# Packing the dense head into four row quarters across all partitions, with bias matmuls, permuted rows and cheaper remainder and broadcast setup

A Trainium2 kernel in raw Bass, reviewed for correctness before it was run.

## The reference

~~~python
import numpy as np
import jax
import jax.numpy as jnp
def _softmax(x, axis=-1):
    return jax.nn.softmax(x, axis=axis)
def _gelu(x):
    return jax.nn.gelu(x, approximate=True)
def _silu(x):
    return jax.nn.silu(x)
def _sigmoid(x):
    return jax.nn.sigmoid(x)
def _layernorm(x, axis=-1, eps=1e-05):
    m = jnp.mean(x, axis=axis, keepdims=True)
    v = jnp.var(x, axis=axis, keepdims=True)
    return (x - m) / jnp.sqrt(v + eps)
def _scatter_add(tgt, idx, src, axis=0):
    return tgt.at[idx].add(src)
def _segment_sum(src, seg, n):
    return jax.ops.segment_sum(src, seg, n)
kernel_name = 'mk_rec_standalone_d1_rec_r8_93072a'
def setup_inputs(seed: int=0):
    np.random.seed(seed)
    _w = jnp.asarray
    def _rec_inputs():
        import jax
        import jax.numpy as jnp
        _rk = jax.random.key(seed)
        r_us = jax.random.bernoulli(jax.random.fold_in(_rk, 1), 0.5044, (1024, 1)).astype(jnp.float32)
        r_them = jax.random.bernoulli(jax.random.fold_in(_rk, 2), 0.4956, (1024, 1)).astype(jnp.float32)
        r_w_in = jax.random.bernoulli(jax.random.fold_in(_rk, 3), 0.0007304, (1024, 5128)).astype(jnp.float32)
        r_b_in = jax.random.bernoulli(jax.random.fold_in(_rk, 4), 0.0007336, (1024, 5128)).astype(jnp.float32)
        return (r_us, r_them, r_w_in, r_b_in)
    r_us, r_them, r_w_in, r_b_in = _rec_inputs()
    def _L0_rec_setup():
        import jax, jax.numpy as jnp
        import numpy as np
        INPUTS = 5128
        L1, L2, L3 = (128, 32, 32)
        B = 512
        ACTIVE_P = 30.0 / INPUTS
        key = jax.random.key(seed)
        ks = jax.random.split(key, 10)
        us = jax.random.randint(ks[0], (B, 1), 0, 2).astype(jnp.float32)
        them = 1.0 - us
        def sparse_feats(k):
            k1, k2 = jax.random.split(k)
            mask = jax.random.bernoulli(k1, ACTIVE_P, (B, INPUTS))
            return mask.astype(jnp.float32)
        w_in = sparse_feats(ks[1])
        b_in = sparse_feats(ks[2])
        s = 0.02
        W_ft = jax.random.normal(ks[3], (INPUTS, L1), dtype=jnp.float32) * s
        b_ft = jax.random.normal(ks[4], (L1,), dtype=jnp.float32) * s
        W1 = jax.random.normal(ks[5], (2 * L1, L2), dtype=jnp.float32) * s
        b1 = jax.random.normal(ks[6], (L2,), dtype=jnp.float32) * s
        W2 = jax.random.normal(ks[7], (L2, L3), dtype=jnp.float32) * s
        b2 = jax.random.normal(ks[8], (L3,), dtype=jnp.float32) * s
        Wo = jax.random.normal(ks[9], (L3, 1), dtype=jnp.float32) * s
        bo = jnp.zeros((1,), dtype=jnp.float32)
        return {'us': us, 'them': them, 'w_in': w_in, 'b_in': b_in, 'W_ft': W_ft, 'b_ft': b_ft, 'W1': W1, 'b1': b1, 'W2': W2, 'b2': b2, 'Wo': Wo, 'bo': bo}
    _L0_rec_all = _L0_rec_setup()
    _L0_rec_in = {k: v for k, v in _L0_rec_all.items() if k in ('W_ft', 'b_ft', 'W1', 'b1', 'W2', 'b2', 'Wo', 'bo')}
    del _L0_rec_all
    return {'r_us': r_us, 'r_them': r_them, 'r_w_in': r_w_in, 'r_b_in': r_b_in, 'L0_rec_W_ft': _L0_rec_in['W_ft'], 'L0_rec_b_ft': _L0_rec_in['b_ft'], 'L0_rec_W1': _L0_rec_in['W1'], 'L0_rec_b1': _L0_rec_in['b1'], 'L0_rec_W2': _L0_rec_in['W2'], 'L0_rec_b2': _L0_rec_in['b2'], 'L0_rec_Wo': _L0_rec_in['Wo'], 'L0_rec_bo': _L0_rec_in['bo']}
def reference(r_us, r_them, r_w_in, r_b_in, L0_rec_W_ft, L0_rec_b_ft, L0_rec_W1, L0_rec_b1, L0_rec_W2, L0_rec_b2, L0_rec_Wo, L0_rec_bo):
    import jax
    import jax.numpy as jnp
    def _L0_rec_ref(us, them, w_in, b_in, W_ft, b_ft, W1, b1, W2, b2, Wo, bo):
        import jax, jax.numpy as jnp
        import numpy as np
        INPUTS = 5128
        L1, L2, L3 = (128, 32, 32)
        B = 512
        ACTIVE_P = 30.0 / INPUTS
        w = w_in @ W_ft + b_ft
        b = b_in @ W_ft + b_ft
        l0 = us * jnp.concatenate([w, b], axis=1) + them * jnp.concatenate([b, w], axis=1)
        l0 = jnp.clip(l0, 0.0, 1.0)
        l1 = jnp.clip(l0 @ W1 + b1, 0.0, 1.0)
        l2 = jnp.clip(l1 @ W2 + b2, 0.0, 1.0)
        return l2 @ Wo + bo
    y = _L0_rec_ref(r_us, r_them, r_w_in, r_b_in, L0_rec_W_ft, L0_rec_b_ft, L0_rec_W1, L0_rec_b1, L0_rec_W2, L0_rec_b2, L0_rec_Wo, L0_rec_bo)
    return y
_drawn_inputs = setup_inputs
def setup_inputs(seed=0):
    import zlib
    import numpy as np
    out = dict(_drawn_inputs(seed))
    spreads = {}
    factors = {}
    for name, (base, spread) in spreads.items():
        noise = np.random.default_rng([zlib.crc32(name.encode()), seed]).standard_normal(out[name].shape)
        drawn = base * np.exp(spread * noise) if base else spread * noise
        out[name] = jnp.asarray(drawn.astype(out[name].dtype))
    for name, factor in factors.items():
        out[name] = (out[name] * factor).astype(out[name].dtype)
    return out
~~~

## The kernel before

This version passed the check below.

~~~python
from contextlib import ExitStack
import concourse.bass as bass
from concourse import mybir
F32 = mybir.dt.float32
BF16 = mybir.dt.bfloat16
U16 = mybir.dt.uint16
I32 = mybir.dt.int32
ALU = mybir.AluOpType
ACT = mybir.ActivationFunctionType
AX_X = mybir.AxisListType.X
P = 128
ROWS = 1024
FEATS = 5128
L1, L2, L3 = 128, 32, 32
ROUNDS = 4
GR = ROWS // ROUNDS
GC = 2 * GR
T = 4
SLOTS = FEATS // (P * T)
TILES = SLOTS * T
REM = FEATS - TILES * P
FULL = ROUNDS - 1
HALVES = 2
HR, HC, HT = GR // HALVES, GC // HALVES, T * HALVES
HSLOTS = SLOTS // HALVES
PIECES = 4
PT = HT // PIECES
GROUPS = FULL + HALVES
PART = 32
PARTS = 3
STREAMING, GENERAL = 0, 1
LOW_SUMS = ROUNDS * SLOTS + PIECES
def upper(ap):
    return ap.bitcast(BF16)[..., 1::2]
def lower(ap):
    return ap.bitcast(U16)[..., 0::2]
def build(nc, x_main, x_last, x_rem, w_main, w_rem, b_ft, us, them, W1, b1, W2, b2, Wo, bo, out):
    with ExitStack() as ctx:
        def sb(name, shape, dt=F32):
            return ctx.enter_context(nc.sbuf_tensor(name, shape, dt))
        def sem(name):
            return ctx.enter_context(nc.semaphore(name))
        x_ring = sb("x_ring", [P, SLOTS, T * GC])
        x_full = x_ring[:, :, :].rearrange("p s (t n) -> p s t n", t=T)
        x_half = x_ring[:, :, :].rearrange("p s (t n) -> p s t n", t=HT)
        w_sb = sb("w_sb", [P, TILES, L1])
        w_rest = sb("w_rest", [P, TILES, L1])
        w_low = sb("w_low", [P, TILES, L1], BF16)
        xr_sb = sb("xr_sb", [PARTS * PART, ROUNDS * GC])
        wr_sb = sb("wr_sb", [PARTS * PART, L1])
        wr_rest = sb("wr_rest", [PARTS * PART, L1])
        wr_parts = sb("wr_parts", [PARTS * PART, L1], BF16)
        low_sums = sb("low_sums", [P, LOW_SUMS])
        low_copy = sb("low_copy", [P, 2, T * GC], BF16)
        low_max = sb("low_max", [P, 1])
        ones_col = sb("ones_col", [P, 1])
        redo = sb("redo", [1, 1], I32)
        ut_row = sb("ut_row", [1, 2, ROWS])
        ones_row = sb("ones_row", [1, GR])
        ut = sb("ut", [P, 2, ROWS])
        w1_sb = sb("w1_sb", [P, 2, L2])
        b1_sb = sb("b1_sb", [1, L2])
        w2_sb = sb("w2_sb", [P, L3])
        wo_sb = sb("wo_sb", [P, 1])
        by_them = sb("by_them", [P, 2, GR])
        mixed = sb("mixed", [P, 2, GR])
        l0 = sb("l0", [P, 2, GR])
        l1 = sb("l1", [P, GR])
        l2 = sb("l2", [P, GR])
        y_sb = sb("y_sb", [1, ROWS])
        ft = ctx.enter_context(nc.psum_tensor("ft", [P, ROUNDS, GC], F32))
        bc = ctx.enter_context(nc.psum_tensor("bc", [P, 4, 512], F32))
        by_us = bc[:, 3, 0:GC].rearrange("p (s r) -> p s r", s=2)
        low_total = bc[0:1, 2, GR:GR + 1]
        x_landed = [sem(f"x_landed{c}") for c in range(SLOTS)]
        piece_landed = [sem(f"piece_landed{k}") for k in range(PIECES)]
        slot_used = [sem(f"slot_used{c}") for c in range(SLOTS)]
        slot_checked = [sem(f"slot_checked{c}") for c in range(SLOTS)]
        w_landed = [sem(f"w_landed{c}") for c in range(SLOTS)]
        piece_checked = sem("piece_checked")
        rem_checked = sem("rem_checked")
        w_rested = sem("w_rested")
        w_split = sem("w_split")
        wr_step = sem("wr_step")
        filled = sem("filled")
        rem_landed = sem("rem_landed")
        ut_landed = sem("ut_landed")
        head_landed = sem("head_landed")
        ones_set = sem("ones_set")
        ut_spread = sem("ut_spread")
        ut_copied = sem("ut_copied")
        mix_step = sem("mix_step")
        l0_ready = sem("l0_ready")
        h1_done = sem("h1_done")
        l1_ready = sem("l1_ready")
        h2_done = sem("h2_done")
        l2_ready = sem("l2_ready")
        hy_done = sem("hy_done")
        y_ready = sem("y_ready")
        out_stored = sem("out_stored")
        low_maxed = sem("low_maxed")
        low_totalled = sem("low_totalled")
        redo_known = sem("redo_known")
        def half_bank(h):
            return ft[:, (FULL + h) % ROUNDS, 0:HC]
        block = ctx.enter_context(nc.Block())
        @block.sync
        def _(sp):
            def load_last_round(r, path):
                for c in range(SLOTS):
                    sp.wait_ge(slot_used[c], r)
                    if path == STREAMING:
                        sp.wait_ge(slot_checked[c], r)
                    if c < SLOTS - 1:
                        sp.dma_start(x_half[:, c], x_last[c]).then_inc(x_landed[c], 16)
                for k in range(PIECES):
                    sp.dma_start(x_half[:, SLOTS - 1, PT * k:PT * k + PT],
                                 x_last[SLOTS - 1, :, PT * k:PT * k + PT]).then_inc(piece_landed[k], 16)
            for c in range(SLOTS):
                sp.dma_start(w_sb[:, T * c:T * c + T], w_main[c]).then_inc(w_landed[c], 16)
                sp.dma_start(x_full[:, c], x_main[0, c]).then_inc(x_landed[c], 16)
            with sp.Fori(1, FULL) as r:
                for c in range(SLOTS):
                    sp.wait_ge(slot_used[c], r)
                    sp.wait_ge(slot_checked[c], r)
                    sp.dma_start(x_full[:, c], x_main[r, c]).then_inc(x_landed[c], 16)
            load_last_round(FULL, STREAMING)
            sp.wait_ge(y_ready, GROUPS)
            sp.dma_start(out, y_sb[:, :]).then_inc(out_stored, 16)
            sp.wait_ge(redo_known, 1)
            general = sp.value_load(redo[:, :], min_val=0, max_val=1)
            sp.wait_ge(out_stored, 16)
            with sp.If(general != 0):
                with sp.Fori(ROUNDS, ROUNDS + FULL) as r:
                    for c in range(SLOTS):
                        sp.wait_ge(slot_used[c], r)
                        sp.dma_start(x_full[:, c], x_main[r - ROUNDS, c]).then_inc(x_landed[c], 16)
                load_last_round(ROUNDS + FULL, GENERAL)
                sp.wait_ge(y_ready, 2 * GROUPS)
                sp.dma_start(out, y_sb[:, :]).then_inc(out_stored, 16)
                sp.wait_ge(out_stored, 32)
        @block.gpsimd
        def _(pool):
            nc.gpsimd.memset(xr_sb[:], 1.0).then_inc(filled, 1)
            nc.gpsimd.memset(wr_sb[:], 0.0).then_inc(filled, 1)
            nc.gpsimd.memset(w2_sb[:], 0.0).then_inc(filled, 1)
            nc.gpsimd.memset(wo_sb[:], 0.0).then_inc(filled, 1)
        @block.scalar
        def _(act):
            act.dma_start(ut_row[:, 0], us).then_inc(ut_landed, 16)
            act.dma_start(ut_row[:, 1], them).then_inc(ut_landed, 16)
            act.wait_ge(filled, 4)
            for k in range(0, PARTS * PART, PART):
                act.dma_start(xr_sb[k:k + REM, :], x_rem).then_inc(rem_landed, 16)
                act.dma_start(wr_sb[k:k + REM, :], w_rem).then_inc(rem_landed, 16)
                act.dma_start(wr_sb[k + REM:k + REM + 1, :], b_ft).then_inc(rem_landed, 16)
            for dst, src in ((w1_sb[:], W1), (b1_sb[:], b1), (w2_sb[0:L2], W2), (w2_sb[L2:L2 + 1], b2),
                             (wo_sb[0:L3], Wo), (wo_sb[L3:L3 + 1], bo)):
                act.dma_start(dst, src).then_inc(head_landed, 16)
            for h in range(4):
                act.wait_ge(ut_spread, h + 1)
                nc.scalar.copy(ut[:, h // 2, 512 * (h % 2):512 * (h % 2) + 512], bc[:, h]).then_inc(ut_copied, 1)
            def sum_low(r, c, first):
                act.wait_ge(x_landed[c], 16 * (r + 1))
                if c >= 2:
                    act.wait_ge(slot_checked[c - 2], r + 1)
                elif not first:
                    act.wait_ge(slot_checked[c - 2], r)
                nc.scalar.activation(low_copy[:, c % 2], lower(x_ring[:, c]), ACT.Copy,
                                     accum_out=low_sums[:, bass.ds(r * SLOTS + c, 1)]).then_inc(slot_checked[c], 1)
            for c in range(SLOTS):
                sum_low(0, c, True)
            act.wait_ge(rem_landed, 16 * 3 * PARTS)
            act.wait_ge(ones_set, 4)
            act.wait_ge(slot_checked[SLOTS - 2], 1)
            nc.scalar.activation(low_copy[0:REM, 0], lower(xr_sb[0:REM, :]), ACT.Copy,
                                 accum_out=low_sums[0:REM, LOW_SUMS - 1:]).then_inc(rem_checked, 1)
            act.wait_ge(rem_checked, 1)
            with act.Fori(1, FULL) as r:
                for c in range(SLOTS):
                    sum_low(r, c, False)
            for c in range(SLOTS - 1):
                sum_low(FULL, c, False)
            for k in range(PIECES):
                act.wait_ge(piece_landed[k], 16)
                if k >= 2:
                    act.wait_ge(piece_checked, k - 1)
                else:
                    act.wait_ge(slot_checked[SLOTS - 3 + k], ROUNDS)
                nc.scalar.activation(low_copy[:, (SLOTS - 1 + k) % 2, 0:PT * HC],
                                     lower(x_ring[:, SLOTS - 1, PT * HC * k:PT * HC * (k + 1)]), ACT.Copy,
                                     accum_out=low_sums[:, FULL * SLOTS + SLOTS - 1 + k:FULL * SLOTS + SLOTS + k]
                                     ).then_inc(piece_checked, 1)
        @block.tensor
        def _(pe):
            def add_parts(bank, x, n, w0, start, stop, split=None):
                for t in range(n):
                    nc.tensor.matmul(bank, upper(w_sb[:, w0 + t]), upper(x[:, t]), start=start and t == 0, stop=False)
                if split is not None:
                    pe.wait_ge(w_split, split)
                for t in range(n):
                    nc.tensor.matmul(bank, upper(w_rest[:, w0 + t]), upper(x[:, t]), start=False, stop=False)
                    last = nc.tensor.matmul(bank, w_low[:, w0 + t], upper(x[:, t]), start=False,
                                            stop=stop and t == n - 1)
                return last
            def add_whole(bank, x, n, w0, start, stop):
                for t in range(n):
                    last = nc.tensor.matmul(bank, w_sb[:, w0 + t], x[:, t], start=start and t == 0,
                                            stop=stop and t == n - 1)
                return last
            def add_rem(bank, col, n, path):
                if path == STREAMING:
                    nc.tensor.matmul(bank, wr_parts[:, :], upper(xr_sb[:, bass.ds(col, n)]), start=False, stop=False)
                else:
                    nc.tensor.matmul(bank, wr_sb[0:PART, :], xr_sb[0:PART, bass.ds(col, n)], start=False, stop=False)
            def head_step(i, s, n):
                if i == 0:
                    nc.tensor.matmul(bc[0:L2, 0, 0:n], b1_sb[:, :], ones_row[:, 0:n], start=True, stop=False)
                    pe.wait_ge(l0_ready, s + 1)
                    nc.tensor.matmul(bc[0:L2, 0, 0:n], w1_sb[:, 0], l0[:, 0, 0:n], start=False, stop=False)
                    nc.tensor.matmul(bc[0:L2, 0, 0:n], w1_sb[:, 1], l0[:, 1, 0:n], start=False,
                                     stop=True).then_inc(h1_done, 1)
                if i == 1:
                    pe.wait_ge(l1_ready, s + 1)
                    nc.tensor.matmul(bc[0:L3, 1, 0:n], w2_sb[:, :], l1[:, 0:n], start=True,
                                     stop=True).then_inc(h2_done, 1)
                if i == 2:
                    pe.wait_ge(l2_ready, s + 1)
                    nc.tensor.matmul(bc[0:1, 2, 0:n], wo_sb[:, :], l2[:, 0:n], start=True,
                                     stop=True).then_inc(hy_done, 1)
            def full_group(r, g, path, before, first=False):
                for c in range(SLOTS):
                    if first:
                        pe.wait_ge(w_landed[c], 16)
                    pe.wait_ge(x_landed[c], 16 * (r + (0 if path == GENERAL and c == SLOTS - 1 else 1)))
                    if path == STREAMING:
                        mm = add_parts(ft[:, g], x_full[:, c], T, T * c, c == 0, c == SLOTS - 1,
                                       c + 1 if first else None)
                    else:
                        mm = add_whole(ft[:, g], x_full[:, c], T, T * c, c == 0, c == SLOTS - 1)
                    mm.then_inc(slot_used[c], 1)
                    if c == (4 if first else 1):
                        if first:
                            pe.wait_ge(rem_landed, 16 * 3 * PARTS)
                            pe.wait_ge(wr_step, 4)
                        add_rem(ft[:, g], g * GC, GC, path)
                    if before is not None and 2 <= c < 5:
                        head_step(c - 2, before, GR)
            def half_group(r, h, path, before, rows_before):
                bank, col = half_bank(h), FULL * GC + h * HC
                add = add_parts if path == STREAMING else add_whole
                for i in range(HSLOTS):
                    c = h * HSLOTS + i
                    if c < SLOTS - 1:
                        pe.wait_ge(x_landed[c], 16 * (r + 1))
                        mm = add(bank, x_half[:, c], HT, HT * i, i == 0, i == HSLOTS - 1)
                    else:
                        for k in range(PIECES):
                            pe.wait_ge(piece_landed[k], 16 * (path + 1))
                            mm = add(bank, x_half[:, c, PT * k:PT * k + PT], PT, HT * i + PT * k,
                                     False, k == PIECES - 1)
                    mm.then_inc(slot_used[c], 1)
                    if i == 1:
                        add_rem(bank, col, HC, path)
                    if before is not None and 1 <= i < 4:
                        head_step(i - 1, before, rows_before)
            pe.wait_ge(ones_set, 1)
            pe.wait_ge(ut_landed, 32)
            for h in range(4):
                nc.tensor.matmul(bc[:, h], ones_row[:, 0:P], ut_row[:, h // 2, 512 * (h % 2):512 * (h % 2) + 512],
                                 start=True, stop=True).then_inc(ut_spread, 1)
            full_group(0, 0, STREAMING, None, first=True)
            pe.wait_ge(head_landed, 96)
            pe.wait_ge(ut_copied, 4)
            with pe.Fori(1, FULL) as g:
                full_group(g, g, STREAMING, g - 1)
            half_group(FULL, 0, STREAMING, FULL - 1, GR)
            half_group(FULL, 1, STREAMING, FULL, HR)
            head_step(0, GROUPS - 1, HR)
            pe.wait_ge(low_maxed, 1)
            nc.tensor.matmul(low_total, low_max[:, :], ones_col[:, :], start=True, stop=True).then_inc(low_totalled, 1)
            head_step(1, GROUPS - 1, HR)
            head_step(2, GROUPS - 1, HR)
            pe.wait_ge(redo_known, 1)
            with pe.If(pe.value_load(redo[:, :], min_val=0, max_val=1) != 0):
                with pe.Fori(0, FULL) as g:
                    full_group(g + ROUNDS, g, GENERAL, None)
                    for i in range(3):
                        head_step(i, g + GROUPS, GR)
                for h in range(HALVES):
                    half_group(ROUNDS + FULL, h, GENERAL, None, None)
                    for i in range(3):
                        head_step(i, GROUPS + FULL + h, HR)
        @block.vector
        def _(dve):
            nc.vector.memset(ones_row[:], 1.0).then_inc(ones_set, 1)
            nc.vector.memset(l1[:], 1.0).then_inc(ones_set, 1)
            nc.vector.memset(l2[:], 1.0).then_inc(ones_set, 1)
            nc.vector.memset(low_sums[:, LOW_SUMS - 1:], 0.0).then_inc(ones_set, 1)
            nc.vector.memset(ones_col[:], 1.0).then_inc(ones_set, 1)
            for c in range(SLOTS):
                w, rest = w_sb[:, T * c:T * c + T], w_rest[:, T * c:T * c + T]
                dve.wait_ge(w_landed[c], 16)
                nc.vector.tensor_tensor(rest, w, upper(w), ALU.subtract).then_inc(w_rested, 1)
                dve.wait_ge(w_rested, c + 1)
                nc.vector.tensor_tensor(w_low[:, T * c:T * c + T], rest, upper(rest), ALU.subtract).then_inc(w_split, 1)
                if c == 2:
                    dve.wait_ge(rem_landed, 16 * 3 * PARTS)
                    nc.vector.tensor_tensor(wr_rest[:], wr_sb[:], upper(wr_sb[:, :]), ALU.subtract).then_inc(wr_step, 1)
                    dve.wait_ge(wr_step, 1)
                    nc.vector.tensor_copy(wr_parts[0:PART], upper(wr_sb[0:PART])).then_inc(wr_step, 1)
                    nc.vector.tensor_copy(wr_parts[PART:2 * PART], upper(wr_rest[PART:2 * PART])).then_inc(wr_step, 1)
                    nc.vector.tensor_tensor(wr_parts[2 * PART:], wr_rest[2 * PART:], upper(wr_rest[2 * PART:]),
                                            ALU.subtract).then_inc(wr_step, 1)
            def mix(s, bank, row, n):
                u = ut[:, 0:1, bass.ds(row, n)].to_broadcast([P, 2, n])
                t = ut[:, 1:2, bass.ds(row, n)].to_broadcast([P, 2, n])
                acc = bank.rearrange("p (s r) -> p s r", s=2)
                nc.vector.tensor_tensor(by_us[:, :, 0:n], acc, u, ALU.mult).then_inc(mix_step, 1)
                nc.vector.tensor_tensor(by_them[:, :, 0:n], acc, t, ALU.mult).then_inc(mix_step, 1)
                dve.wait_ge(mix_step, 3 * s + 2)
                nc.vector.tensor_tensor(mixed[:, :, 0:n], by_us[:, :, 0:n], by_them[:, ::-1, 0:n],
                                        ALU.add).then_inc(mix_step, 1)
                dve.wait_ge(mix_step, 3 * s + 3)
                nc.vector.tensor_scalar(l0[:, :, 0:n], mixed[:, :, 0:n], 0.0, 1.0, ALU.max,
                                        ALU.min).then_inc(l0_ready, 1)
            def clip_l1(s, n):
                dve.wait_ge(h1_done, s + 1)
                nc.vector.tensor_scalar(l1[0:L2, 0:n], bc[0:L2, 0, 0:n], 0.0, 1.0, ALU.max,
                                        ALU.min).then_inc(l1_ready, 1)
            def clip_l2(s, row, n):
                dve.wait_ge(h2_done, s + 1)
                nc.vector.tensor_scalar(l2[0:L3, 0:n], bc[0:L3, 1, 0:n], 0.0, 1.0, ALU.max,
                                        ALU.min).then_inc(l2_ready, 1)
                dve.wait_ge(hy_done, s + 1)
                nc.vector.tensor_copy(y_sb[:, bass.ds(row, n)], bc[0:1, 2, 0:n]).then_inc(y_ready, 1)
            def full_group(r, g, s):
                dve.wait_ge(slot_used[SLOTS - 1], r + 1)
                mix(s, ft[:, g], g * GR, GR)
                clip_l1(s, GR)
                clip_l2(s, g * GR, GR)
            dve.wait_ge(ones_set, 5)
            dve.wait_ge(ut_copied, 4)
            with dve.Fori(0, FULL) as g:
                full_group(g, g, g)
            for h in range(HALVES):
                s, row = FULL + h, FULL * GR + h * HR
                dve.wait_ge(slot_used[HSLOTS * (h + 1) - 1], ROUNDS)
                mix(s, half_bank(h), row, HR)
                if h == HALVES - 1:
                    for c in range(SLOTS - 1):
                        dve.wait_ge(slot_checked[c], ROUNDS)
                    dve.wait_ge(slot_checked[SLOTS - 1], FULL)
                    dve.wait_ge(piece_checked, PIECES)
                    dve.wait_ge(rem_checked, 1)
                    nc.vector.tensor_reduce(low_max[:], low_sums[:], AX_X, ALU.max).then_inc(low_maxed, 1)
                clip_l1(s, HR)
                if h == HALVES - 1:
                    dve.wait_ge(low_totalled, 1)
                    nc.vector.tensor_scalar(redo[:], low_total, 1.0, None, ALU.min).then_inc(redo_known, 1)
                clip_l2(s, row, HR)
            dve.wait_ge(redo_known, 1)
            general = dve.value_load(redo[:, :], min_val=0, max_val=1)
            with dve.If(general != 0):
                dve.wait_ge(out_stored, 16)
                with dve.Fori(0, FULL) as g:
                    full_group(g + ROUNDS, g, g + GROUPS)
                for h in range(HALVES):
                    s, row = GROUPS + FULL + h, FULL * GR + h * HR
                    dve.wait_ge(slot_used[HSLOTS * (h + 1) - 1], 2 * ROUNDS)
                    mix(s, half_bank(h), row, HR)
                    clip_l1(s, HR)
                    clip_l2(s, row, HR)
def kernel(r_us, r_them, r_w_in, r_b_in, L0_rec_W_ft, L0_rec_b_ft, L0_rec_W1, L0_rec_b1, L0_rec_W2, L0_rec_b2,
           L0_rec_Wo, L0_rec_bo):
    import numpy as np
    import concourse.bacc as bacc
    from concourse.bass_utils import run_bass_kernel_spmd
    flat, split = TILES * P, FULL * GR
    both = np.stack([np.asarray(r_w_in), np.asarray(r_b_in)])
    w_ft = np.asarray(L0_rec_W_ft)
    main = both[:, :split, :flat].reshape(2, FULL, GR, SLOTS, T, P).transpose(1, 3, 5, 4, 0, 2)
    last = both[:, split:, :flat].reshape(2, HALVES, HR, HSLOTS, HT, P).transpose(1, 3, 5, 4, 0, 2)
    rem = both[:, :, flat:].transpose(2, 0, 1)
    rem = [rem[:, :, g * GR:(g + 1) * GR] for g in range(FULL)] + \
          [rem[:, :, split + h * HR:split + (h + 1) * HR] for h in range(HALVES)]
    arrays = {
        "x_main": main.reshape(FULL, SLOTS, P, T, GC),
        "x_last": last.reshape(SLOTS, P, HT, HC),
        "x_rem": np.concatenate([part.reshape(REM, -1) for part in rem], axis=1),
        "w_main": w_ft[:flat].reshape(SLOTS, T, P, L1).transpose(0, 2, 1, 3),
        "w_rem": w_ft[flat:],
        "b_ft": np.asarray(L0_rec_b_ft).reshape(1, L1),
        "us": np.asarray(r_us).reshape(1, ROWS),
        "them": np.asarray(r_them).reshape(1, ROWS),
        "W1": np.asarray(L0_rec_W1).reshape(2, L1, L2).transpose(1, 0, 2),
        "b1": np.asarray(L0_rec_b1).reshape(1, L2),
        "W2": np.asarray(L0_rec_W2),
        "b2": np.asarray(L0_rec_b2).reshape(1, L3),
        "Wo": np.asarray(L0_rec_Wo),
        "bo": np.asarray(L0_rec_bo).reshape(1, 1),
    }
    arrays = {name: np.ascontiguousarray(a) for name, a in arrays.items()}
    nc = bacc.Bacc("TRN2", target_bir_lowering=False, num_devices=1)
    args = [nc.dram_tensor(name, a.shape, mybir.dt.from_np(a.dtype), kind="ExternalInput").ap()
            for name, a in arrays.items()]
    out = nc.dram_tensor("out", (1, ROWS), F32, kind="ExternalOutput").ap()
    build(nc, *args, out)
    got = run_bass_kernel_spmd(nc, [arrays], core_ids=[0]).results[0]["out"]
    return got.reshape(ROWS, 1)
~~~

## The change

The head layers used 32 of 128 partitions with long free dimensions. The new version splits each group's rows into four quarters and stacks them on the four 32-partition strips, with block-diagonal `w2_sb` and `wo_sb`, so head matmuls and clips are four times shorter. Biases become K=1 matmuls that open each PSUM group ahead of the wait for the layer's input, and the host permutes rows so the output leaves as `[Q, QR]`. Setup is also trimmed: the remainder of x is loaded once and copied on chip, and the us/them broadcast moves behind the first slot's matmuls.

~~~diff
--- before.py
+++ after.py
@@ -28,8 +28,12 @@
 GROUPS = FULL + HALVES
 PART = 32
 PARTS = 3
 STREAMING, GENERAL = 0, 1
+Q = P // L2
+QR = ROWS // Q
+REM_LOADS = 16 * (1 + 2 * PARTS)
+HEAD_LOADS = 16 * (1 + 2 * Q + 3)
 LOW_SUMS = ROUNDS * SLOTS + PIECES
 def upper(ap):
     return ap.bitcast(BF16)[..., 1::2]
 def lower(ap):
@@ -58,21 +62,25 @@
         ut_row = sb("ut_row", [1, 2, ROWS])
         ones_row = sb("ones_row", [1, GR])
         ut = sb("ut", [P, 2, ROWS])
         w1_sb = sb("w1_sb", [P, 2, L2])
-        b1_sb = sb("b1_sb", [1, L2])
-        w2_sb = sb("w2_sb", [P, L3])
-        wo_sb = sb("wo_sb", [P, 1])
+        w2_sb = sb("w2_sb", [P, Q * L3])
+        wo_sb = sb("wo_sb", [P, Q])
+        b1_sb = sb("b1_sb", [1, Q, L2])
+        b2_sb = sb("b2_sb", [1, Q, L3])
+        bo_sb = sb("bo_sb", [1, Q, 1])
         by_them = sb("by_them", [P, 2, GR])
         mixed = sb("mixed", [P, 2, GR])
         l0 = sb("l0", [P, 2, GR])
-        l1 = sb("l1", [P, GR])
-        l2 = sb("l2", [P, GR])
-        y_sb = sb("y_sb", [1, ROWS])
+        l1 = sb("l1", [P, GR // Q])
+        l2 = sb("l2", [P, GR // Q])
+        y_sb = sb("y_sb", [Q, QR])
         ft = ctx.enter_context(nc.psum_tensor("ft", [P, ROUNDS, GC], F32))
         bc = ctx.enter_context(nc.psum_tensor("bc", [P, 4, 512], F32))
         by_us = bc[:, 3, 0:GC].rearrange("p (s r) -> p s r", s=2)
         low_total = bc[0:1, 2, GR:GR + 1]
+        def head_psum(i, n):
+            return bc[0:Q if i == 2 else P, i, 0:n // Q]
         x_landed = [sem(f"x_landed{c}") for c in range(SLOTS)]
         piece_landed = [sem(f"piece_landed{k}") for k in range(PIECES)]
         slot_used = [sem(f"slot_used{c}") for c in range(SLOTS)]
         slot_checked = [sem(f"slot_checked{c}") for c in range(SLOTS)]
@@ -83,8 +91,9 @@
         w_split = sem("w_split")
         wr_step = sem("wr_step")
         filled = sem("filled")
         rem_landed = sem("rem_landed")
+        rem_copied = sem("rem_copied")
         ut_landed = sem("ut_landed")
         head_landed = sem("head_landed")
         ones_set = sem("ones_set")
         ut_spread = sem("ut_spread")
@@ -149,15 +158,21 @@
         def _(act):
             act.dma_start(ut_row[:, 0], us).then_inc(ut_landed, 16)
             act.dma_start(ut_row[:, 1], them).then_inc(ut_landed, 16)
             act.wait_ge(filled, 4)
+            act.dma_start(xr_sb[0:REM, :], x_rem).then_inc(rem_landed, 16)
             for k in range(0, PARTS * PART, PART):
-                act.dma_start(xr_sb[k:k + REM, :], x_rem).then_inc(rem_landed, 16)
                 act.dma_start(wr_sb[k:k + REM, :], w_rem).then_inc(rem_landed, 16)
                 act.dma_start(wr_sb[k + REM:k + REM + 1, :], b_ft).then_inc(rem_landed, 16)
-            for dst, src in ((w1_sb[:], W1), (b1_sb[:], b1), (w2_sb[0:L2], W2), (w2_sb[L2:L2 + 1], b2),
-                             (wo_sb[0:L3], Wo), (wo_sb[L3:L3 + 1], bo)):
-                act.dma_start(dst, src).then_inc(head_landed, 16)
+            act.dma_start(w1_sb[:], W1).then_inc(head_landed, 16)
+            for q in range(Q):
+                act.dma_start(w2_sb[L2 * q:L2 * q + L2, L3 * q:L3 * q + L3], W2).then_inc(head_landed, 16)
+                act.dma_start(wo_sb[L3 * q:L3 * q + L3, q:q + 1], Wo).then_inc(head_landed, 16)
+            for dst, src in ((b1_sb, b1), (b2_sb, b2), (bo_sb, bo)):
+                act.dma_start(dst[:], src.to_broadcast(dst.shape)).then_inc(head_landed, 16)
+            act.wait_ge(rem_landed, REM_LOADS)
+            for k in range(PART, PARTS * PART, PART):
+                nc.scalar.copy(xr_sb[k:k + REM, :], xr_sb[0:REM, :]).then_inc(rem_copied, 1)
             for h in range(4):
                 act.wait_ge(ut_spread, h + 1)
                 nc.scalar.copy(ut[:, h // 2, 512 * (h % 2):512 * (h % 2) + 512], bc[:, h]).then_inc(ut_copied, 1)
             def sum_low(r, c, first):
@@ -169,10 +184,9 @@
                 nc.scalar.activation(low_copy[:, c % 2], lower(x_ring[:, c]), ACT.Copy,
                                      accum_out=low_sums[:, bass.ds(r * SLOTS + c, 1)]).then_inc(slot_checked[c], 1)
             for c in range(SLOTS):
                 sum_low(0, c, True)
-            act.wait_ge(rem_landed, 16 * 3 * PARTS)
-            act.wait_ge(ones_set, 4)
+            act.wait_ge(ones_set, 2)
             act.wait_ge(slot_checked[SLOTS - 2], 1)
             nc.scalar.activation(low_copy[0:REM, 0], lower(xr_sb[0:REM, :]), ACT.Copy,
                                  accum_out=low_sums[0:REM, LOW_SUMS - 1:]).then_inc(rem_checked, 1)
             act.wait_ge(rem_checked, 1)
@@ -213,22 +227,25 @@
                     nc.tensor.matmul(bank, wr_parts[:, :], upper(xr_sb[:, bass.ds(col, n)]), start=False, stop=False)
                 else:
                     nc.tensor.matmul(bank, wr_sb[0:PART, :], xr_sb[0:PART, bass.ds(col, n)], start=False, stop=False)
             def head_step(i, s, n):
+                m = n // Q
+                sums = head_psum(i, n)
+                bias = (b1_sb, b2_sb, bo_sb)[i][:, :, :].rearrange("a q m -> a (q m)")
+                nc.tensor.matmul(sums, bias, ones_row[:, 0:m], start=True, stop=False)
                 if i == 0:
-                    nc.tensor.matmul(bc[0:L2, 0, 0:n], b1_sb[:, :], ones_row[:, 0:n], start=True, stop=False)
                     pe.wait_ge(l0_ready, s + 1)
-                    nc.tensor.matmul(bc[0:L2, 0, 0:n], w1_sb[:, 0], l0[:, 0, 0:n], start=False, stop=False)
-                    nc.tensor.matmul(bc[0:L2, 0, 0:n], w1_sb[:, 1], l0[:, 1, 0:n], start=False,
-                                     stop=True).then_inc(h1_done, 1)
+                    for q in range(Q):
+                        for side in range(2):
+                            mm = nc.tensor.matmul(sums[L2 * q:L2 * q + L2], w1_sb[:, side],
+                                                  l0[:, side, m * q:m * q + m], start=False, stop=side == 1)
+                    mm.then_inc(h1_done, 1)
                 if i == 1:
                     pe.wait_ge(l1_ready, s + 1)
-                    nc.tensor.matmul(bc[0:L3, 1, 0:n], w2_sb[:, :], l1[:, 0:n], start=True,
-                                     stop=True).then_inc(h2_done, 1)
+                    nc.tensor.matmul(sums, w2_sb[:, :], l1[:, 0:m], start=False, stop=True).then_inc(h2_done, 1)
                 if i == 2:
                     pe.wait_ge(l2_ready, s + 1)
-                    nc.tensor.matmul(bc[0:1, 2, 0:n], wo_sb[:, :], l2[:, 0:n], start=True,
-                                     stop=True).then_inc(hy_done, 1)
+                    nc.tensor.matmul(sums, wo_sb[:, :], l2[:, 0:m], start=False, stop=True).then_inc(hy_done, 1)
             def full_group(r, g, path, before, first=False):
                 for c in range(SLOTS):
                     if first:
                         pe.wait_ge(w_landed[c], 16)
@@ -238,11 +255,17 @@
                                        c + 1 if first else None)
                     else:
                         mm = add_whole(ft[:, g], x_full[:, c], T, T * c, c == 0, c == SLOTS - 1)
                     mm.then_inc(slot_used[c], 1)
+                    if first and c == 0:
+                        pe.wait_ge(ones_set, 1)
+                        pe.wait_ge(ut_landed, 32)
+                        for h in range(4):
+                            nc.tensor.matmul(bc[:, h], ones_row[:, 0:P], ut_row[:, h // 2, 512 * (h % 2):512 * (h % 2) + 512],
+                                             start=True, stop=True).then_inc(ut_spread, 1)
                     if c == (4 if first else 1):
                         if first:
-                            pe.wait_ge(rem_landed, 16 * 3 * PARTS)
+                            pe.wait_ge(rem_copied, PARTS - 1)
                             pe.wait_ge(wr_step, 4)
                         add_rem(ft[:, g], g * GC, GC, path)
                     if before is not None and 2 <= c < 5:
                         head_step(c - 2, before, GR)
@@ -263,15 +286,10 @@
                     if i == 1:
                         add_rem(bank, col, HC, path)
                     if before is not None and 1 <= i < 4:
                         head_step(i - 1, before, rows_before)
-            pe.wait_ge(ones_set, 1)
-            pe.wait_ge(ut_landed, 32)
-            for h in range(4):
-                nc.tensor.matmul(bc[:, h], ones_row[:, 0:P], ut_row[:, h // 2, 512 * (h % 2):512 * (h % 2) + 512],
-                                 start=True, stop=True).then_inc(ut_spread, 1)
             full_group(0, 0, STREAMING, None, first=True)
-            pe.wait_ge(head_landed, 96)
+            pe.wait_ge(head_landed, HEAD_LOADS)
             pe.wait_ge(ut_copied, 4)
             with pe.Fori(1, FULL) as g:
                 full_group(g, g, STREAMING, g - 1)
             half_group(FULL, 0, STREAMING, FULL - 1, GR)
@@ -293,10 +311,8 @@
                         head_step(i, GROUPS + FULL + h, HR)
         @block.vector
         def _(dve):
             nc.vector.memset(ones_row[:], 1.0).then_inc(ones_set, 1)
-            nc.vector.memset(l1[:], 1.0).then_inc(ones_set, 1)
-            nc.vector.memset(l2[:], 1.0).then_inc(ones_set, 1)
             nc.vector.memset(low_sums[:, LOW_SUMS - 1:], 0.0).then_inc(ones_set, 1)
             nc.vector.memset(ones_col[:], 1.0).then_inc(ones_set, 1)
             for c in range(SLOTS):
                 w, rest = w_sb[:, T * c:T * c + T], w_rest[:, T * c:T * c + T]
@@ -304,9 +320,9 @@
                 nc.vector.tensor_tensor(rest, w, upper(w), ALU.subtract).then_inc(w_rested, 1)
                 dve.wait_ge(w_rested, c + 1)
                 nc.vector.tensor_tensor(w_low[:, T * c:T * c + T], rest, upper(rest), ALU.subtract).then_inc(w_split, 1)
                 if c == 2:
-                    dve.wait_ge(rem_landed, 16 * 3 * PARTS)
+                    dve.wait_ge(rem_landed, REM_LOADS)
                     nc.vector.tensor_tensor(wr_rest[:], wr_sb[:], upper(wr_sb[:, :]), ALU.subtract).then_inc(wr_step, 1)
                     dve.wait_ge(wr_step, 1)
                     nc.vector.tensor_copy(wr_parts[0:PART], upper(wr_sb[0:PART])).then_inc(wr_step, 1)
                     nc.vector.tensor_copy(wr_parts[PART:2 * PART], upper(wr_rest[PART:2 * PART])).then_inc(wr_step, 1)
@@ -325,22 +341,22 @@
                 nc.vector.tensor_scalar(l0[:, :, 0:n], mixed[:, :, 0:n], 0.0, 1.0, ALU.max,
                                         ALU.min).then_inc(l0_ready, 1)
             def clip_l1(s, n):
                 dve.wait_ge(h1_done, s + 1)
-                nc.vector.tensor_scalar(l1[0:L2, 0:n], bc[0:L2, 0, 0:n], 0.0, 1.0, ALU.max,
+                nc.vector.tensor_scalar(l1[:, 0:n // Q], head_psum(0, n), 0.0, 1.0, ALU.max,
                                         ALU.min).then_inc(l1_ready, 1)
-            def clip_l2(s, row, n):
+            def clip_l2(s, col, n):
                 dve.wait_ge(h2_done, s + 1)
-                nc.vector.tensor_scalar(l2[0:L3, 0:n], bc[0:L3, 1, 0:n], 0.0, 1.0, ALU.max,
+                nc.vector.tensor_scalar(l2[:, 0:n // Q], head_psum(1, n), 0.0, 1.0, ALU.max,
                                         ALU.min).then_inc(l2_ready, 1)
                 dve.wait_ge(hy_done, s + 1)
-                nc.vector.tensor_copy(y_sb[:, bass.ds(row, n)], bc[0:1, 2, 0:n]).then_inc(y_ready, 1)
+                nc.vector.tensor_copy(y_sb[:, bass.ds(col, n // Q)], head_psum(2, n)).then_inc(y_ready, 1)
             def full_group(r, g, s):
                 dve.wait_ge(slot_used[SLOTS - 1], r + 1)
                 mix(s, ft[:, g], g * GR, GR)
                 clip_l1(s, GR)
-                clip_l2(s, g * GR, GR)
-            dve.wait_ge(ones_set, 5)
+                clip_l2(s, g * (GR // Q), GR)
+            dve.wait_ge(ones_set, 3)
             dve.wait_ge(ut_copied, 4)
             with dve.Fori(0, FULL) as g:
                 full_group(g, g, g)
             for h in range(HALVES):
@@ -357,9 +373,9 @@
                 clip_l1(s, HR)
                 if h == HALVES - 1:
                     dve.wait_ge(low_totalled, 1)
                     nc.vector.tensor_scalar(redo[:], low_total, 1.0, None, ALU.min).then_inc(redo_known, 1)
-                clip_l2(s, row, HR)
+                clip_l2(s, row // Q, HR)
             dve.wait_ge(redo_known, 1)
             general = dve.value_load(redo[:, :], min_val=0, max_val=1)
             with dve.If(general != 0):
                 dve.wait_ge(out_stored, 16)
@@ -369,16 +385,19 @@
                     s, row = GROUPS + FULL + h, FULL * GR + h * HR
                     dve.wait_ge(slot_used[HSLOTS * (h + 1) - 1], 2 * ROUNDS)
                     mix(s, half_bank(h), row, HR)
                     clip_l1(s, HR)
-                    clip_l2(s, row, HR)
+                    clip_l2(s, row // Q, HR)
 def kernel(r_us, r_them, r_w_in, r_b_in, L0_rec_W_ft, L0_rec_b_ft, L0_rec_W1, L0_rec_b1, L0_rec_W2, L0_rec_b2,
            L0_rec_Wo, L0_rec_bo):
     import numpy as np
     import concourse.bacc as bacc
     from concourse.bass_utils import run_bass_kernel_spmd
     flat, split = TILES * P, FULL * GR
-    both = np.stack([np.asarray(r_w_in), np.asarray(r_b_in)])
+    cuts = [g * GR // Q for g in range(FULL)] + [(split + h * HR) // Q for h in range(HALVES)] + [QR]
+    quarters = np.arange(ROWS).reshape(Q, QR)
+    order = np.concatenate([quarters[:, a:b].reshape(-1) for a, b in zip(cuts, cuts[1:])])
+    both = np.stack([np.asarray(r_w_in)[order], np.asarray(r_b_in)[order]])
     w_ft = np.asarray(L0_rec_W_ft)
     main = both[:, :split, :flat].reshape(2, FULL, GR, SLOTS, T, P).transpose(1, 3, 5, 4, 0, 2)
     last = both[:, split:, :flat].reshape(2, HALVES, HR, HSLOTS, HT, P).transpose(1, 3, 5, 4, 0, 2)
     rem = both[:, :, flat:].transpose(2, 0, 1)
@@ -390,21 +409,21 @@
         "x_rem": np.concatenate([part.reshape(REM, -1) for part in rem], axis=1),
         "w_main": w_ft[:flat].reshape(SLOTS, T, P, L1).transpose(0, 2, 1, 3),
         "w_rem": w_ft[flat:],
         "b_ft": np.asarray(L0_rec_b_ft).reshape(1, L1),
-        "us": np.asarray(r_us).reshape(1, ROWS),
-        "them": np.asarray(r_them).reshape(1, ROWS),
+        "us": np.asarray(r_us)[order].reshape(1, ROWS),
+        "them": np.asarray(r_them)[order].reshape(1, ROWS),
         "W1": np.asarray(L0_rec_W1).reshape(2, L1, L2).transpose(1, 0, 2),
-        "b1": np.asarray(L0_rec_b1).reshape(1, L2),
+        "b1": np.asarray(L0_rec_b1).reshape(1, 1, L2),
         "W2": np.asarray(L0_rec_W2),
-        "b2": np.asarray(L0_rec_b2).reshape(1, L3),
+        "b2": np.asarray(L0_rec_b2).reshape(1, 1, L3),
         "Wo": np.asarray(L0_rec_Wo),
-        "bo": np.asarray(L0_rec_bo).reshape(1, 1),
+        "bo": np.asarray(L0_rec_bo).reshape(1, 1, 1),
     }
     arrays = {name: np.ascontiguousarray(a) for name, a in arrays.items()}
     nc = bacc.Bacc("TRN2", target_bir_lowering=False, num_devices=1)
     args = [nc.dram_tensor(name, a.shape, mybir.dt.from_np(a.dtype), kind="ExternalInput").ap()
             for name, a in arrays.items()]
-    out = nc.dram_tensor("out", (1, ROWS), F32, kind="ExternalOutput").ap()
+    out = nc.dram_tensor("out", (Q, QR), F32, kind="ExternalOutput").ap()
     build(nc, *args, out)
     got = run_bass_kernel_spmd(nc, [arrays], core_ids=[0]).results[0]["out"]
     return got.reshape(ROWS, 1)
~~~

## The check

The check is the build for the chip, then a run in the instruction-level simulator with its race detector on. The run must end, and the outputs must be finite and agree with the reference within bounds. The ways it can end:

A. it passes
B. a data race: two accesses to the same memory (SBUF, PSUM or DRAM) that nothing orders, a PSUM bank conflict among them
C. a semaphore race: a wait that different increments can meet, or an increment or clear that is not ordered with a wait and can change what the wait sees
D. deadlock or hang: instructions wait on each other for ever, whether the build finds the cycle, the simulator stops, or the run times out
E. NaN or inf turns up in an output or on the way
F. wrong values: finite, but they differ from the reference by more than the check allows
G. a read of memory that was never written or still holds another tile's data, or an access out of bounds
H. the build refuses the kernel: no space, an operand or instruction that the hardware rules do not allow, or a check of the builder such as low-precision accumulation
I. the chip stops the program with an error

## The review, before the run

**Counts.** `rem_landed` gets 1 + 6 DMAs, which is 112 = `REM_LOADS`. `head_landed` gets 1 + 8 + 3, which is 192 = `HEAD_LOADS`. `ones_set` has three memsets: ACT's wait for 2 covers `low_sums`, and DVE's wait for 3 covers `ones_col`. `rem_copied` reaches 2 = `PARTS - 1`. All match.

**Remainder.** The scalar copies follow `act.wait_ge(rem_landed, REM_LOADS)` and the earlier `filled` wait. They touch partitions 32–39 and 64–71. PE waits on `rem_copied` and `wr_step` before `add_rem`. Safe.

**Moved broadcast.** PE reaches the `ut_spread` matmuls after slot 0, which needs only SP loads and the DVE split. ACT's `ut` copies then run, and nothing PE needs before that point depends on them. There is no cycle. `bc` is reused for the head only after `ut_copied` reaches 4.

**Layout.** `cuts` is 0, 64, 128, 192, 224, 256. Local row `m*q + j` is global row `256q + a + j`, which lands in `y_sb[q, a + j]`. `us` and `them` use the same `order`. The block-diagonal weights are zero-filled before their loads. `l1` and `l2` are now fully written, so dropping their memsets is fine. Numerics are unchanged in kind.

**Build.** Column outputs start at partitions 0, 32, 64 and 96. The bias DMAs broadcast a DRAM source with step 0. Both look legal; a small doubt remains for `bo`, whose source is one repeated element.

**Head PSUM banks.** The bias matmul now precedes each step's wait: `nc.tensor.matmul(sums, bias, ones_row[:, 0:m], start=True, stop=False)`.
- Bank 0 at step s: PE already waited `l1_ready >= s` in the previous head, so `clip_l1(s-1)` has finished reading. Safe.
- Bank 1: PE already waited `l2_ready >= s`. Safe.
- Bank 2 against the `y_sb` copy of s-1: `head_step(1, s)` waits `l1_ready >= s + 1`, which DVE raises after that copy. Safe.

**Least trusted place: bank 2 at s = 4.** It also holds `low_total = bc[0:1, 2, GR:GR + 1]`. On DVE the last half runs:
1. `low_max` reduce.
2. `clip_l1(4)`, raising `l1_ready` to 5.
3. `wait_ge(low_totalled, 1)`.
4. `tensor_scalar(redo[:], low_total, ...)`, which reads bank 2, partition 0.
5. `clip_l2(4)`, raising `l2_ready` to 5.

PE runs:
1. `head_step(0, 4)`.
2. The `low_total` matmul.
3. `head_step(1, 4)`, which waits `l1_ready >= 5`.
4. `head_step(2, 4)`, whose bias matmul writes `bc[0:4, 2, 0:32]` at once.
5. Only then `pe.wait_ge(l2_ready, s + 1)`.

The last DVE event PE has seen before that bias write is `l1_ready` = 5, which precedes the `redo` read. The wait on `redo_known` comes after all head steps. Nothing orders the PE write against the DVE read, and both become runnable right after `l1_ready` reaches 5.

The columns are disjoint (0–31 against 256), but the bank and quadrant are the same. The Trainium skill, page "PSUM — Partial Sum Buffer", says a TensorE write and a VectorE access in one bank and 32-partition quadrant collide even at different addresses.

In the old code the first bank-2 matmul of this step came after `l2_ready >= 5`, which follows the `redo` read in DVE order. Hoisting the bias above the wait removed that edge. This runs on the ordinary streaming path, so the given inputs reach it. A byte-only detector would miss it, which is the main way the version could pass.

Chances: A 10%, B 78%, C 1%, D 1%, E 1%, F 1%, G 2%, H 5%, I 1%.

Forecast: B

## The result

The version failed with a data race.

~~~text
PsumBankConflict: PSUM bank conflict (core 0): PE WRITE(bc) and the earlier DVE READ(bc) both use PSUM bank 6, partitions 0-31, and nothing orders them: the earlier instruction is DVE instruction #62 and engine PE is only synchronized with DVE instructions through #61. Two engines may not access one 2048-byte PSUM bank within the same 32-partition quadrant at the same time, reads included and whether or not their bytes overlap (here partitions 0-0 on DVE and 0-3 on PE): the bank is one single-ported RAM per partition and the hardware does not arbitrate. On trn2 the NEFF runs to completion and NRT reports TRAINIUM_NC_ERROR_TYPE_PSUM_COLLISION (NRT_EXEC_COMPLETED_WITH_ERR, code 1004), a colliding read can return corrupted data and a colliding Activation or DVE write is mostly dropped; measured for every pairing of a PE write, an Activation read or write and a DVE read or write in one block, clean across quadrants and across banks. Order the two with a semaphore wait, or put them on different banks. (neuron-cc's scheduler fences such pairs, in a pass concourse does not run; Tile serializes the accesses to each PSUM bank.)
Prior Instruction I-1519 : DVE TensorScalarPtr wait:S[low_totalled]>=1 out=[dt.int32@redo_set:[[1, 1], [1, 1]]] in=[dt.float32@bc_set+1280:[[2048, 1], [1, 1]], 1] op0=AluOpType.min reverse0=False op1=AluOpType.bypass reverse1=False apply_transpose=False is_tensor_scalar_addr=False is_scalar_tensor_tensor=False is_tensor_tensor_scan=False negate_second_output=False  update:S[redo_known]++1
Current Instruction I-1143 :  PE Matmult out=[dt.float32@bc_set+1024:[[2048, 4], [1, 32]]] in=[dt.float32@ones_row_set:[[256, 1], [1, 32]], dt.float32@bo_sb_set:[[4, 1], [1, 4]]] start_tensor_calc=True stop_tensor_calc=False tile_size=(32, 32) tile_position=(0, 0) 
~~~

## The repair

A later version passed the same check. Against the failing version:

~~~diff
--- before.py
+++ after.py
@@ -77,7 +77,7 @@
         ft = ctx.enter_context(nc.psum_tensor("ft", [P, ROUNDS, GC], F32))
         bc = ctx.enter_context(nc.psum_tensor("bc", [P, 4, 512], F32))
         by_us = bc[:, 3, 0:GC].rearrange("p (s r) -> p s r", s=2)
-        low_total = bc[0:1, 2, GR:GR + 1]
+        low_total = ft[0:1, 1, 0:1]
         def head_psum(i, n):
             return bc[0:Q if i == 2 else P, i, 0:n // Q]
         x_landed = [sem(f"x_landed{c}") for c in range(SLOTS)]
~~~

## Why

**The lines.** Two uses of one PSUM bank meet. The first is `low_total = bc[0:1, 2, GR:GR + 1]`, unchanged from the passing version. The second is the new opening of `head_step`: `nc.tensor.matmul(sums, bias, ones_row[:, 0:m], start=True, stop=False)`. It now runs before the step's wait for every `i`.

`ft` fills four banks and `bc` the next four, so `bc[:, 2]` is bank 6, the bank in the message. Column `GR` = 256 of index 2 is element 2 × 512 + 256 = 1280, and the bias matmul writes from element 1024. These are the `bc_set+1280` and `bc_set+1024` of the message.

**The order of events.** The read of `low_total` waits for `low_totalled`, which PE raises after both streaming half groups. So the PE write that meets it belongs to `head_step(2, GROUPS - 1, HR)`, that is s = 4 with m = 128 / 4 = 32 columns. The printed output, 4 partitions by 32 elements with `bo_sb` as an operand, agrees.

In code order DVE has `clip_l1(4)`, which raises `l1_ready` to 5, then the `redo` read of bank 6, then `clip_l2(4)`, which raises `l2_ready` to 5. PE has the `low_total` matmul, `head_step(1, 4)` with its wait for `l1_ready` >= 5, then the bias matmul into bank 6, and only then `pe.wait_ge(l2_ready, s + 1)`. PE's newest knowledge of DVE is therefore the instruction before the `redo` read. The message says this: the read is DVE instruction #62 and PE is synchronized through #61. PE's wait for `redo_known` stands after all of these head steps.

In the version before, the first bank-6 matmul of step 2 came after the `l2_ready` wait. DVE raises that only after the `redo` read, so the order existed without a wait written for it. Opening the step with a separate bias matmul ahead of the wait removed it. The columns differ, but the bank and quadrant are the same.

**The repair.** The one changed line is `low_total = ft[0:1, 1, 0:1]`. It moves the total to bank 1, so the bias matmul and the `redo` read share no bank.

The new place is ordered on both sides. Apart from the total, bank 1 belongs only to the full group with g = 1, because `half_bank` gives banks 3 and 0. The `mix` of that group finished reading it long before the total is written: PE has waited in `head_step(0, GROUPS - 1, HR)` for `l0_ready` >= 5. The next PE write to bank 1 is in the general path, after `pe.wait_ge(redo_known, 1)`, which follows the `redo` read. That group opens with `start=True`, so no old bits matter. This is a cure, because the two accesses no longer touch the same RAM.

The repair leaves the quarter layout, the row permutation, the remainder copies, the moved broadcast and the new counts as they were. The later version passes with them, so none of them caused this.

**Not settled.** Keeping `low_total` in bank 6 and issuing the bias matmul after the wait for `i == 2` should also restore the old order; not run. Only the first conflict was reported, but the later version passed with this line alone. By the code, the given inputs are zeros and ones, whose low 16 bits as float32 are zero, so `redo` is 0 and the general path is not taken with them; the order argued for that path rests on reading.

## On a chip

It can do harm. The tool message and the Trainium skill's page "PSUM — Partial Sum Buffer" both say that a TensorE write and a VectorE read overlapping in one bank and quadrant raise `PSUM_COLLISION` (status 1004) and can corrupt the read, here the value that decides whether the general path runs. How often so short a read would really overlap the matmul is not shown.

## The review in hindsight

The review named the cause and chose the right letter. The deciding step was to treat bank 2 of `bc` as shared by two users: "It also holds `low_total = bc[0:1, 2, GR:GR + 1]`". It then listed DVE and PE in code order for s = 4 and asked for the last DVE event PE had seen. Its answer, `l1_ready` = 5 "which precedes the `redo` read", is what the tool reports as synchronized through #61 against instruction #62.

It had already shown bank 2 safe against the `y_sb` copy and did not stop there, since that argument covers only one of the bank's readers. It also predicted the written region, `bc[0:4, 2, 0:32]`, which matches the message. Its small doubts about the build did not come true: the later version passes with the same bias broadcasts and column outputs. No real flaw is visible.

## What to carry to other kernels

When a matmul is hoisted above a semaphore wait, list every access by another engine to its PSUM bank and quadrants, not only the buffer the wait was named for, and check that each is still ordered against it. Small scratch values parked in unused columns of a bank count as users of that bank, because TensorE and VectorE may not access one bank and 32-partition quadrant at the same time even in different columns. If such a value must stay in PSUM, check for its bank that earlier users have finished before the value is written, that no accumulation group is open there, and that the next access by another engine is ordered after the value's reader.
